# A change to a kernel

A Trainium2 kernel in raw Bass. Each change is traced through the code before it is run; then its result is given, and at the end why.

## The inputs

From the reference program:

~~~python
kernel_name = 'mk_dlrm_tower_d1_rec_r8_ca6f78'
~~~

The reference program's inputs, by name, type and shape:

~~~text
r_dense_features: float32 [2048, 128]
ids: int32 [2048, 26]
tbl_0: float32 [1000, 128]
tbl_1: float32 [12500, 128]
tbl_2: float32 [1250, 128]
tbl_3: float32 [125000, 128]
tbl_4: float32 [1250, 128]
tbl_5: float32 [1250, 128]
tbl_6: float32 [1250, 128]
tbl_7: float32 [1000, 128]
tbl_8: float32 [1000, 128]
tbl_9: float32 [12500, 128]
tbl_10: float32 [1000, 128]
tbl_11: float32 [1250, 128]
tbl_12: float32 [1250, 128]
tbl_13: float32 [1250, 128]
tbl_14: float32 [1250, 128]
tbl_15: float32 [1000, 128]
tbl_16: float32 [1250, 128]
tbl_17: float32 [12500, 128]
tbl_18: float32 [12500, 128]
tbl_19: float32 [1250, 128]
tbl_20: float32 [1250, 128]
tbl_21: float32 [1250, 128]
tbl_22: float32 [1000, 128]
tbl_23: float32 [1000, 128]
tbl_24: float32 [1250, 128]
tbl_25: float32 [1250, 128]
W_top1: float32 [607, 512]
b_top1: float32 [512]
W_top2: float32 [512, 256]
b_top2: float32 [256]
W_top3: float32 [256, 1]
~~~

## The kernel

This version passes the check below.

~~~python
from contextlib import ExitStack
import concourse.bass as bass
from concourse import mybir
F32 = mybir.dt.float32
F32R = mybir.dt.float32r
I32 = mybir.dt.int32
ALU = mybir.AluOpType
ACT = mybir.ActivationFunctionType
P = 128
D = 128
QUAD = 32
J = P // QUAD
BANK = 512
BLOCK = 4
E_RING = 10
X_SLOTS = 2
HOT_RING = 4
GATHER_GROUP = 4
HOT_TABLES = [7, 7, 7, 7]
ONE_HOT_ROWS = 1000
ALONE = 0
GROUPS = [4, 4, 4, 4]
def runs(positions):
    out = []
    for i, x in enumerate(positions):
        if out and x == out[-1][1] + out[-1][2]:
            out[-1][2] += 1
        else:
            out.append([i, x, 1])
    return out
def dlrm_kernel(nc, dense, ids, id_columns, tables, w1, b1, w2, b2, w3, out):
    B = dense.shape[0]
    TILES = B // P
    F = len(tables)
    V = F + 1
    PAIRS = V * (V - 1) // 2
    N1, N2 = w2.shape
    M1, M2 = N1 // P, N2 // P
    CH = 3
    PC = PAIRS // CH
    assert PC * CH == PAIRS and PC <= P and sum(GROUPS) == TILES and B == P * TILES
    hot = [f for f in range(F) if tables[f].shape[0] == ONE_HOT_ROWS]
    KR = 125
    KC = ONE_HOT_ROWS // KR
    NH = max(HOT_TABLES)
    BLOCKS = TILES // BLOCK
    assert len(hot) >= NH == HOT_TABLES[0] and len(HOT_TABLES) == BLOCKS
    units = [(n, i) for n in range(BLOCKS) for i in range(HOT_TABLES[n])]
    units_to = [sum(HOT_TABLES[:n]) for n in range(BLOCKS + 1)]
    UNITS = len(units)
    FIRST = units_to[1]
    members = []
    for t in range(TILES):
        arrive = [0] + [f + 1 for f in range(F) if f not in hot[:HOT_TABLES[t // BLOCK]]]
        members.append([arrive[g:g + GATHER_GROUP] for g in range(0, len(arrive), GATHER_GROUP)])
    group_at = [sum(len(m) for m in members[:t]) for t in range(TILES)]
    ring_rows = [0] * E_RING
    gathers_by = []
    for k, m in enumerate(m for tile in members for m in tile):
        ring_rows[k % E_RING] += len(m) - (0 in m)
        gathers_by.append(ring_rows[k % E_RING])
    XW = P * V
    PAD = QUAD - V
    first_pair = [g * (V - 1) - g * (g - 1) // 2 for g in range(V)]
    g_first = [sum(GROUPS[:g]) for g in range(len(GROUPS))]
    g_last = [g_first[g] + GROUPS[g] - 1 for g in range(len(GROUPS))]
    group_of = [g for g, w in enumerate(GROUPS) for _ in range(w)]
    STEPS = UNITS * KC
    def steps_before(t):
        n, k = divmod(t, BLOCK)
        here, then = units_to[min(n + 1, BLOCKS)] * KC, units_to[min(n + 2, BLOCKS)] * KC
        return here + (then - here) * k // BLOCK
    BURSTS = 4
    FILLS = [range(r, min(r + J, V - 1)) for r in range(0, V - 1, J)]
    rows_of = lambda g: [("rows", g, r) for r in FILLS]
    pairs_of = lambda g: [("pairs", g, c) for c in range(CH)]
    layer1_of = lambda g: [("layer1", g, m) for m in range(M1)]
    layer2_of = lambda g: [("layer2", g, m) for m in range(M2)]
    layer3_of = lambda g: [("layer3", g, 0)]
    after = {(t, i): [] for t in range(TILES) for i in range(BURSTS)}
    before = {t: [] for t in range(TILES + 1)}
    for g, e in enumerate(g_last):
        left = TILES - 1 - e
        if left >= 4:
            after[e + 1, 0] += rows_of(g)[:4]
            after[e + 1, 1] += rows_of(g)[4:]
            after[e + 1, 2] += pairs_of(g)[:1]
            after[e + 1, 3] += pairs_of(g)[1:]
            if left > 4:
                places = [(e + 2, 0), (e + 2, 2), (e + 3, 0), (e + 3, 2), (e + 4, 0), (e + 4, 2), (e + 5, 3)]
            else:
                places = [(e + 2, 0), (e + 2, 1), (e + 2, 2), (e + 2, 3), (e + 3, 1), (e + 3, 2), (e + 3, 3)]
            for place, part in zip(places, layer1_of(g) + layer2_of(g) + layer3_of(g)):
                after[place].append(part)
        else:
            before[e + 1] += rows_of(g) + pairs_of(g) + layer1_of(g) + layer2_of(g) + layer3_of(g)
    def mixed(picks, others):
        out = []
        for n, piece in enumerate(others):
            out += [piece] + picks[len(picks) * n // len(others):len(picks) * (n + 1) // len(others)]
        return out if others else list(picks)
    def steps_after(t, i):
        s0, s1 = steps_before(t), steps_before(t + 1)
        return min(s1, s0 - (-(s1 - s0) // BURSTS) * (i + 1))
    def between(t, i):
        picks = [("pick", t, s) for s in range(steps_after(t, i - 1), steps_after(t, i))]
        turns = [("turn", t + 1, g) for g in range(2 * i, 2 * i + 2)
                 if t + 1 < TILES - ALONE and g < len(members[t + 1])]
        return mixed(picks, mixed(after[t, i], turns))
    def at_first():
        out = []
        for s in range(steps_before(0)):
            out.append(("pick", 0, s))
            out += [("turn", 0, g) for g in range(len(members[0]))
                    if s + 1 == steps_before(0) * (4 * len(members[0]) + 6 * (g + 1)) // (10 * len(members[0]))]
        return out
    def at_start_of(t):
        return before[t] + [("turn", t, g) for g in range(len(members[t]) if TILES - ALONE <= t < TILES else 0)]
    use_at = {}
    for t in range(TILES + 1):
        for piece in before[t] + [x for i in range(BURSTS) for x in after.get((t, i), [])]:
            use_at[piece] = len(use_at)
    ctx = ExitStack()
    with ctx:
        def sb(name, shape, dt=F32):
            return ctx.enter_context(nc.sbuf_tensor(name, shape, dt))
        def sem(name):
            return ctx.enter_context(nc.semaphore(name))
        ident = sb("ident", [P, P])
        ids_sb = sb("ids_sb", [P, TILES * F], I32)
        row_of_i = sb("row_of_i", [P, KC], I32)
        row_of = sb("row_of", [P, KC])
        rows_in = sb("rows_in", [P, E_RING, GATHER_GROUP, D])
        vecs = sb("vecs", [P, X_SLOTS, XW + PAD])
        tab_hi = sb("tab_hi", [P, NH, KC, D], F32R)
        tab_lo = sb("tab_lo", [P, NH, KC, D], F32R)
        id_rows = sb("id_rows", [P, 2, BANK], I32)
        hots = sb("hots", [P, HOT_RING, BANK], F32R)
        picked = sb("picked", [P, 2, NH, BANK])
        gram = sb("gram", [P, V - 1, BLOCK, QUAD])
        pairs_row = sb("pairs_row", [P, J, PAIRS])
        pairs_col = sb("pairs_col", [P, CH, BLOCK, J, QUAD])
        dense_col = sb("dense_col", [P, 2, BLOCK, P])
        w1_dense = sb("w1_dense", [P, 2, N1])
        w1_pairs = sb("w1_pairs", [P, CH, N1])
        w2_sb = sb("w2_sb", [P, M1, N2])
        w3_sb = sb("w3_sb", [P, M2])
        b1_sb = sb("b1_sb", [P, M1])
        b2_sb = sb("b2_sb", [P, M2])
        h1 = sb("h1", [P, M1, BANK])
        h2 = sb("h2", [P, M2, BANK])
        y_sb = sb("y_sb", [P, TILES])
        flat = {"h1": h1[:, :, :].rearrange("p m n -> p (m n)"), "h2": h2[:, :, :].rearrange("p m n -> p (m n)"),
                "gram": gram[:, :, :, :].rearrange("p g k q -> p (g k q)"),
                "pairs_row": pairs_row[:, :, :].rearrange("p j n -> p (j n)")}
        rooms = [("h1", 0), ("h1", 1), ("h2", 0), ("gram", 0), ("gram", 1), ("gram", 2), ("pairs_row", 0)]
        stage = [flat[name][0:KR, n * KC * D:(n + 1) * KC * D] for name, n in rooms]
        turn_ps = ctx.enter_context(nc.psum_tensor("turn_ps", [P, BANK], F32))
        gram_ps = [ctx.enter_context(nc.psum_tensor(f"gram_ps{i}", [P, BANK], F32)) for i in range(2)]
        mlp_ps = [ctx.enter_context(nc.psum_tensor(f"mlp_ps{i}", [P, BANK], F32)) for i in range(2)]
        pick_ps = [ctx.enter_context(nc.psum_tensor(f"pick_ps{i}", [P, BANK], F32)) for i in range(2)]
        ids_ps = ctx.enter_context(nc.psum_tensor("ids_ps", [P, BANK], F32))
        ids_landed = sem("ids_landed")
        landed = [sem(f"landed{s}") for s in range(E_RING)]
        dense_landed = [sem(f"dense_landed{s}") for s in range(2)]
        table_landed = [sem(f"table_landed{i}") for i in range(NH)]
        id_rows_landed = [sem(f"id_rows_landed{s}") for s in range(2)]
        weights_landed = sem("weights_landed")
        ident_ready = sem("ident_ready")
        row_of_made = sem("row_of_made")
        row_of_ready = sem("row_of_ready")
        pads_zero = sem("pads_zero")
        w1_added = sem("w1_added")
        table_hi = sem("table_hi")
        table_lo = sem("table_lo")
        turned = sem("turned")
        turn_taken = sem("turn_taken")
        vecs_ready = sem("vecs_ready")
        ids_shown = sem("ids_shown")
        hot_made = sem("hot_made")
        hot_used = sem("hot_used")
        pick_taken = sem("pick_taken")
        gram_done = sem("gram_done")
        gram_taken = sem("gram_taken")
        bank_full = [sem(f"bank_full{i}") for i in range(2)]
        bank_taken = [sem(f"bank_taken{i}") for i in range(2)]
        y_stored = sem("y_stored")
        WEIGHT_LOADS = 2 + CH + 4
        block = ctx.enter_context(nc.Block())
        def wait_taken(eng, number):
            eng.wait_ge(bank_taken[number % 2], number // 2 + 1)
        def slot_vecs(t):
            return vecs[:, t % X_SLOTS, 0:XW].rearrange("p (s v) -> p s v", v=V)
        def unit_ids(u):
            n, i = units[u]
            return id_columns[hot[i]:hot[i] + 1, n * BANK:(n + 1) * BANK].to_broadcast([P, BANK])
        def units_shown(t):
            return min(UNITS, -(-min(STEPS, steps_before(t + 1) + HOT_RING) // KC))
        @block.sync
        def _(sp):
            sp.dma_start(ids_sb[:, :], ids.rearrange("(p t) f -> p (t f)", t=TILES)).then_inc(ids_landed, 16)
            def load_dense(t):
                k = group_at[t]
                if k >= E_RING:
                    sp.wait_ge(turned, k - E_RING + 1)
                sp.dma_start(rows_in[:, k % E_RING, 0, :],
                             dense.rearrange("(p t) d -> t p d", t=TILES)[t]).then_inc(dense_landed[t % 2], 16)
            def load_ids(u):
                if u >= 2 and u - 2 < FIRST:
                    sp.wait_ge(hot_made, KC * (u - 1))
                elif u >= 2:
                    sp.wait_ge(ids_shown, u - 2 - FIRST + 1)
                sp.dma_start(id_rows[:, u % 2, :], unit_ids(u)).then_inc(id_rows_landed[u % 2], 16)
            def load_table(i):
                sp.dma_start(stage[i], tables[hot[i]].rearrange("(p c) d -> p (c d)", c=KC)
                             ).then_inc(table_landed[i], 16)
            load_table(0)
            load_ids(0)
            load_ids(1)
            load_table(1)
            load_dense(0)
            for i in range(2, NH):
                load_table(i)
            load_dense(1)
            sp.dma_start(w1_dense[:, 0, :], w1[0:D, :]).then_inc(weights_landed, 16)
            sp.dma_start(w1_dense[:, 1, :], w1[D + PAIRS:2 * D + PAIRS, :]).then_inc(weights_landed, 16)
            for c in range(CH):
                sp.dma_start(w1_pairs[0:PC, c, :], w1[D + c * PC:D + (c + 1) * PC, :]).then_inc(weights_landed, 16)
            sp.dma_start(w2_sb[:, :, :], w2.rearrange("(k p) n -> p k n", p=P)).then_inc(weights_landed, 16)
            sp.dma_start(w3_sb[:, :], w3.rearrange("(k p) n -> p (k n)", p=P),
                         allow_slow_non_contiguous=True).then_inc(weights_landed, 16)
            sp.dma_start(b1_sb[:, :], b1.rearrange("(k p) -> p k", p=P),
                         allow_slow_non_contiguous=True).then_inc(weights_landed, 16)
            sp.dma_start(b2_sb[:, :], b2.rearrange("(k p) -> p k", p=P),
                         allow_slow_non_contiguous=True).then_inc(weights_landed, 16)
            for u in range(2, FIRST):
                load_ids(u)
            u = units_to[1]
            for t in range(TILES):
                while u < units_shown(t):
                    load_ids(u)
                    u += 1
                if t + 2 < TILES:
                    load_dense(t + 2)
            wait_taken(sp, use_at["layer3", len(GROUPS) - 1, 0])
            sp.dma_start(out.rearrange("(p t) n -> p (t n)", t=TILES), y_sb[:, :]).then_inc(y_stored, 16)
            sp.wait_ge(y_stored, 16)
        @block.gpsimd
        def _(pool):
            nc.gpsimd.memset(ident[:, :], 0.0).then_inc(row_of_made, 1)
            pool.wait_ge(row_of_made, 1)
            nc.gpsimd.affine_select(out=ident[:, :], in_=ident[:, :], compare_op=ALU.not_equal, fill=1.0, base=0,
                                    pattern=[[-1, P]], channel_multiplier=1).then_inc(ident_ready, 1)
            nc.gpsimd.iota(row_of_i[:, :], [[1, KC]], base=0, channel_multiplier=KC).then_inc(row_of_made, 1)
            pool.wait_ge(ids_landed, 16)
            for t in range(TILES):
                for g, group in enumerate(members[t]):
                    k = group_at[t] + g
                    if k >= E_RING:
                        pool.wait_ge(turned, k - E_RING + 1)
                    for i, pos in enumerate(group):
                        if pos == 0:
                            continue
                        f = pos - 1
                        nc.gpsimd.indirect_dma_start(
                            rows_in[:, k % E_RING, i, :], None, tables[f],
                            bass.IndirectOffsetOnAxis(ap=ids_sb[:, t * F + f:t * F + f + 1], axis=0),
                        ).then_inc(landed[k % E_RING], 16)
        @block.tensor
        def _(pe):
            def take_bank(number):
                if number >= 2:
                    wait_taken(pe, number - 2)
                return number % 2
            def turn(t, g):
                k = group_at[t] + g
                pe.wait_ge(landed[k % E_RING], 16 * gathers_by[k])
                if g == 0:
                    pe.wait_ge(dense_landed[t % 2], 16 * (t // 2 + 1))
                if k >= 1:
                    pe.wait_ge(turn_taken, k)
                for i in range(len(members[t][g])):
                    mm = nc.tensor.transpose(turn_ps[:, i * P:(i + 1) * P],
                                             rows_in[:, k % E_RING, i, :], ident[:, :])
                mm.then_inc(turned, 1)
            def pick(s):
                u, c = divmod(s, KC)
                i = units[u][1]
                if u < NH and c == 0:
                    pe.wait_ge(table_lo, i + 1)
                    pe.wait_ge(table_hi, i + 1)
                if c == 0 and u >= 2:
                    pe.wait_ge(pick_taken, u - 1)
                pe.wait_ge(hot_made, s + 1)
                nc.tensor.matmul(pick_ps[u % 2][:, :], tab_hi[0:KR, i, c, :], hots[0:KR, s % HOT_RING, :],
                                 start=(c == 0), stop=False)
                nc.tensor.matmul(pick_ps[u % 2][:, :], tab_lo[0:KR, i, c, :], hots[0:KR, s % HOT_RING, :],
                                 start=False, stop=(c == KC - 1)).then_inc(hot_used, 1)
            def products(t, i):
                flat = vecs[:, t % X_SLOTS, :]
                h, q0 = divmod(i * QUAD // BURSTS, QUAD // 2)
                if i == 0:
                    pe.wait_ge(vecs_ready, t + 1)
                if t >= 1 and q0 == 0:
                    pe.wait_ge(gram_taken, 2 * (t - 1) + h + 1)
                for q in range(q0, q0 + QUAD // BURSTS):
                    for j in range(J):
                        s = QUAD * j + QUAD // 2 * h + q
                        mm = nc.tensor.matmul(gram_ps[h][QUAD * j:QUAD * (j + 1), q * V:(q + 1) * V],
                                              flat[:, s * V:s * V + QUAD], flat[:, s * V:(s + 1) * V],
                                              start=True, stop=True)
                if q == QUAD // 2 - 1:
                    mm.then_inc(gram_done, 1)
            def rows(g, fill):
                w = GROUPS[g] * QUAD
                if fill[0] == 0:
                    pe.wait_ge(gram_taken, 2 * (g_last[g] + 1))
                b = take_bank(use_at["rows", g, fill])
                for i, f in enumerate(fill):
                    mm = nc.tensor.transpose(mlp_ps[b][0:w, i * P:(i + 1) * P],
                                             gram[:, f, 0:GROUPS[g], :].rearrange("p k q -> p (k q)"), ident[:, :])
                mm.then_inc(bank_full[b], 1)
            def pairs(g, c):
                w = GROUPS[g] * QUAD
                if c == 0:
                    wait_taken(pe, use_at["rows", g, FILLS[-1]])
                b = take_bank(use_at["pairs", g, c])
                for j in range(J):
                    mm = nc.tensor.transpose(mlp_ps[b][0:PC, j * w:(j + 1) * w],
                                             pairs_row[0:w, j, c * PC:(c + 1) * PC], ident[0:w, 0:w])
                mm.then_inc(bank_full[b], 1)
            def layer1(g, m):
                n = GROUPS[g] * P
                if g == 0 and m == 0:
                    pe.wait_ge(w1_added, 1)
                    pe.wait_ge(weights_landed, 16 * WEIGHT_LOADS)
                if m == 0:
                    pe.wait_ge(vecs_ready, g_last[g] + 1)
                    wait_taken(pe, use_at["pairs", g, CH - 1])
                b = take_bank(use_at["layer1", g, m])
                nc.tensor.matmul(mlp_ps[b][:, 0:n], w1_dense[:, 0, m * P:(m + 1) * P],
                                 dense_col[:, g % 2, 0:GROUPS[g], :].rearrange("p k s -> p (k s)"),
                                 start=True, stop=False)
                for c in range(CH):
                    mm = nc.tensor.matmul(
                        mlp_ps[b][:, 0:n], w1_pairs[0:PC, c, m * P:(m + 1) * P],
                        pairs_col[0:PC, c, 0:GROUPS[g], :, :].rearrange("p k j q -> p (k j q)"),
                        start=False, stop=(c == CH - 1))
                mm.then_inc(bank_full[b], 1)
            def layer2(g, m):
                n = GROUPS[g] * P
                b = take_bank(use_at["layer2", g, m])
                for k in range(M1):
                    wait_taken(pe, use_at["layer1", g, k])
                    mm = nc.tensor.matmul(mlp_ps[b][:, 0:n], w2_sb[:, k, m * P:(m + 1) * P], h1[:, k, 0:n],
                                          start=(k == 0), stop=(k == M1 - 1))
                mm.then_inc(bank_full[b], 1)
            def layer3(g, _):
                b = take_bank(use_at["layer3", g, 0])
                for m in range(M2):
                    wait_taken(pe, use_at["layer2", g, m])
                for k in range(GROUPS[g]):
                    for m in range(M2):
                        mm = nc.tensor.matmul(mlp_ps[b][:, k:k + 1], h2[:, m, k * P:(k + 1) * P], w3_sb[:, m:m + 1],
                                              start=(m == 0), stop=(m == M2 - 1))
                mm.then_inc(bank_full[b], 1)
            share = {"pick": lambda t, s: pick(s), "turn": turn, "rows": rows, "pairs": pairs, "layer1": layer1,
                     "layer2": layer2, "layer3": layer3}
            pe.wait_ge(ident_ready, 1)
            pe.wait_ge(pads_zero, X_SLOTS)
            for name, x, y in at_first():
                share[name](x, y)
            for t in range(TILES):
                for name, x, y in at_start_of(t):
                    share[name](x, y)
                for i in range(BURSTS):
                    products(t, i)
                    for name, x, y in between(t, i):
                        share[name](x, y)
            for name, x, y in at_start_of(TILES):
                share[name](x, y)
        @block.vector
        def _(dve):
            def bank_ready(number):
                dve.wait_ge(bank_full[number % 2], number // 2 + 1)
                return number % 2
            def low_half(i):
                dve.wait_ge(table_landed[i], 16)
                dve.wait_ge(table_hi, i + 1)
                nc.vector.tensor_tensor(tab_lo[0:KR, i, :, :].rearrange("p c d -> p (c d)"), stage[i],
                                        tab_hi[0:KR, i, :, :].rearrange("p c d -> p (c d)"),
                                        ALU.subtract).then_inc(table_lo, 1)
            def hot(s):
                u, c = divmod(s, KC)
                if c == 0:
                    if u < FIRST:
                        dve.wait_ge(id_rows_landed[u % 2], 16 * (u // 2 + 1))
                    else:
                        dve.wait_ge(ids_shown, u - FIRST + 1)
                if c == HOT_RING and u + 1 < NH:
                    low_half(u + 1)
                if s >= HOT_RING:
                    dve.wait_ge(hot_used, s - HOT_RING + 1)
                nc.vector.tensor_scalar(hots[0:KR, s % HOT_RING, :], (id_rows[:, u % 2, :] if u < FIRST else ids_ps[:, :])[0:KR, :], row_of[0:KR, c:c + 1], None,
                                        ALU.is_equal).then_inc(hot_made, 1)
            def take_products(t, h):
                g = group_of[t]
                k = t - g_first[g]
                dve.wait_ge(gram_done, 2 * t + h + 1)
                nc.vector.tensor_copy(
                    gram[:, :, k, QUAD // 2 * h:QUAD // 2 * (h + 1)].rearrange("p g q -> p q g"),
                    gram_ps[h][:, 0:QUAD // 2 * V].rearrange("p (q g) -> p q g", g=V)[:, :, 0:V - 1],
                ).then_inc(gram_taken, 1)
            def rows(g, fill):
                w = GROUPS[g] * QUAD
                b = bank_ready(use_at["rows", g, fill])
                for i, f in enumerate(fill):
                    src = mlp_ps[b][0:w, i * P:(i + 1) * P].rearrange("p (j v) -> p j v", j=J)
                    op = nc.vector.tensor_copy(
                        pairs_row[0:w, :, first_pair[f]:first_pair[f] + V - 1 - f], src[:, :, f + 1:V])
                op.then_inc(bank_taken[b], 1)
            def pairs(g, c):
                w = GROUPS[g]
                b = bank_ready(use_at["pairs", g, c])
                nc.vector.tensor_copy(
                    pairs_col[0:PC, c, 0:w, :, :].rearrange("p k j q -> p j k q"),
                    mlp_ps[b][0:PC, 0:J * w * QUAD].rearrange("p (j k q) -> p j k q", j=J, q=QUAD),
                ).then_inc(bank_taken[b], 1)
            def pick(t, s):
                if s + HOT_RING < STEPS:
                    hot(s + HOT_RING)
            share = {"pick": pick, "rows": rows, "pairs": pairs}
            def do_share(pieces):
                for name, x, y in pieces:
                    if name in share:
                        share[name](x, y)
            for s in range(X_SLOTS):
                nc.vector.memset(vecs[:, s, XW:XW + PAD], 0.0).then_inc(pads_zero, 1)
            dve.wait_ge(row_of_made, 2)
            nc.vector.tensor_copy(row_of[:, :], row_of_i[:, :]).then_inc(row_of_ready, 1)
            dve.wait_ge(row_of_ready, 1)
            low_half(0)
            for s in range(HOT_RING):
                hot(s)
            do_share(at_first())
            dve.wait_ge(weights_landed, 16 * WEIGHT_LOADS)
            nc.vector.tensor_tensor(w1_dense[:, 0, :], w1_dense[:, 0, :], w1_dense[:, 1, :],
                                    ALU.add).then_inc(w1_added, 1)
            for t in range(TILES):
                do_share(at_start_of(t))
                for i in range(BURSTS):
                    do_share(between(t, i))
                    if (i + 1) % (BURSTS // 2) == 0:
                        take_products(t, i // (BURSTS // 2))
            do_share(at_start_of(TILES))
        @block.scalar
        def _(act):
            def high_half(i):
                act.wait_ge(table_landed[i], 16)
                nc.scalar.copy(tab_hi[0:KR, i, :, :].rearrange("p c d -> p (c d)"), stage[i]).then_inc(table_hi, 1)
            def show_ids(u):
                act.wait_ge(id_rows_landed[u % 2], 16 * (u // 2 + 1))
                act.wait_ge(hot_made, KC * u)
                nc.scalar.copy(ids_ps[:, :], id_rows[:, u % 2, :]).then_inc(ids_shown, 1)
            def take_pick(u):
                n, i = units[u]
                act.wait_ge(hot_used, KC * (u + 1))
                if n >= 2:
                    act.wait_ge(vecs_ready, BLOCK * (n - 1))
                nc.scalar.copy(picked[:, n % 2, i, :], pick_ps[u % 2][:, :]).then_inc(pick_taken, 1)
            def pick(t, s):
                ahead = s + HOT_RING
                u, c = divmod(s, KC)
                if ahead % KC == 0 and FIRST * KC <= ahead < STEPS:
                    show_ids(ahead // KC)
                if c == KC - 1:
                    take_pick(u)
                    if u < FIRST - 1:
                        place_picked(0, range(u, u + 1))
                if c == 0 and u + 2 < NH:
                    high_half(u + 2)
            def take_turned(t, g):
                g_of, slot = group_of[t], slot_vecs(t)
                if t >= X_SLOTS and g == 0:
                    act.wait_ge(gram_done, 2 * (t - X_SLOTS + 1))
                act.wait_ge(turned, group_at[t] + g + 1)
                if g == 0:
                    nc.scalar.copy(dense_col[:, g_of % 2, t - g_first[g_of], :], turn_ps[:, 0:P])
                for i, pos, n in runs(members[t][g]):
                    op = nc.scalar.copy(slot[:, :, pos:pos + n].rearrange("p s v -> p v s"),
                                        turn_ps[:, i * P:(i + n) * P].rearrange("p (v s) -> p v s", v=n))
                op.then_inc(turn_taken, 1)
            def place_picked(t, which):
                n, k = divmod(t, BLOCK)
                if not which:
                    return
                act.wait_ge(pick_taken, units_to[n] + which[-1] + 1)
                for i, pos, m in runs([hot[i] + 1 for i in which]):
                    i += which[0]
                    op = nc.scalar.copy(slot_vecs(t)[:, :, pos:pos + m].rearrange("p s v -> p v s"),
                                        picked[:, n % 2, i:i + m, k * P:(k + 1) * P])
                if which[-1] == HOT_TABLES[n] - 1:
                    op.then_inc(vecs_ready, 1)
            def bank_ready(number):
                act.wait_ge(bank_full[number % 2], number // 2 + 1)
                return number % 2
            def layer1(g, m):
                n = GROUPS[g] * P
                if g == 0 and m == 0:
                    act.wait_ge(table_lo, NH)
                    act.wait_ge(weights_landed, 16 * WEIGHT_LOADS)
                b = bank_ready(use_at["layer1", g, m])
                nc.scalar.activation(h1[:, m, 0:n], mlp_ps[b][:, 0:n], ACT.Relu,
                                     bias=b1_sb[:, m:m + 1]).then_inc(bank_taken[b], 1)
            def layer2(g, m):
                n = GROUPS[g] * P
                b = bank_ready(use_at["layer2", g, m])
                nc.scalar.activation(h2[:, m, 0:n], mlp_ps[b][:, 0:n], ACT.Relu,
                                     bias=b2_sb[:, m:m + 1]).then_inc(bank_taken[b], 1)
            def layer3(g, _):
                b = bank_ready(use_at["layer3", g, 0])
                nc.scalar.copy(y_sb[:, g_first[g]:g_first[g] + GROUPS[g]],
                               mlp_ps[b][:, 0:GROUPS[g]]).then_inc(bank_taken[b], 1)
            share = {"pick": pick, "turn": take_turned, "layer1": layer1, "layer2": layer2, "layer3": layer3}
            def do_share(pieces):
                for name, x, y in pieces:
                    if name in share:
                        share[name](x, y)
            high_half(0)
            high_half(1)
            do_share(at_first())
            place_picked(0, range(FIRST - 1, FIRST))
            for t in range(TILES):
                do_share(at_start_of(t))
                if TILES - ALONE <= t:
                    place_picked(t, range(HOT_TABLES[-1]))
                placed = 0
                for i in range(BURSTS):
                    do_share(between(t, i))
                    if i >= BURSTS - 2 and t + 1 < TILES - ALONE:
                        n, k = divmod(t + 1, BLOCK)
                        done = HOT_TABLES[n] if k else steps_after(t, i) // KC - units_to[n]
                        place_picked(t + 1, range(placed, done))
                        placed = done
            do_share(at_start_of(TILES))
def kernel(**inputs):
    import numpy as np
    import concourse.bacc as bacc
    from concourse.bass_utils import run_bass_kernel_spmd
    nc = bacc.Bacc("TRN2", target_bir_lowering=False, num_devices=1)
    arrays = {}
    def dram_in(name, a):
        a = np.ascontiguousarray(a)
        arrays[name] = a
        return nc.dram_tensor(name, a.shape, mybir.dt.from_np(a.dtype), kind="ExternalInput").ap()
    ids = np.asarray(inputs["ids"])
    B, F = ids.shape
    tiles = B // P
    dense = dram_in("dense", inputs["r_dense_features"])
    ids_ap = dram_in("ids", ids)
    id_columns = dram_in("id_columns", ids.reshape(P, tiles, F).transpose(2, 1, 0).reshape(F, B))
    tables = [dram_in(f"tbl_{f}", inputs[f"tbl_{f}"]) for f in range(F)]
    weights = [dram_in(n, inputs[n]) for n in ("W_top1", "b_top1", "W_top2", "b_top2", "W_top3")]
    out = nc.dram_tensor("y", (B, 1), F32, kind="ExternalOutput").ap()
    dlrm_kernel(nc, dense, ids_ap, id_columns, tables, *weights, out)
    r = run_bass_kernel_spmd(nc, [arrays], core_ids=[0])
    return r.results[0]["y"]
~~~

## The check

Each version is built for the chip and then run in the instruction-level simulator with its race detector on. The run must end, and the outputs must be finite and agree with the reference within bounds. A version can fail by a data race, a semaphore race, a deadlock, NaN or inf, wrong values, a read of memory that it has not written, or a refusal by the build. The simulator fills memory that was never written with NaN and refuses most reads of bytes that still belong to an earlier tile. The race detector takes semaphore waits and drains, with what follows from them, as order. Queue order serves between TensorE's matmuls and transposes, except in the row-tile case below; on another engine it does not order a compute instruction's write after an earlier compute instruction's read, whatever the distance. It also counts as data races, when nothing orders them, two engines on one PSUM bank and 32-partition quadrant, reads included; two matmuls from different row tiles of one tiling mode into one bank and quadrant; and two Pool instructions in which different Q7 cores both read or both write the same 16 partitions, the cores being counted from each operand's start partition. A wait on an engine's compute instruction covers its earlier compute instructions. Most reads of SBUF or PSUM bytes last written under another tensor's name are refused, padding included.

## Change 1, to the kernel above

~~~diff
--- before.py
+++ after.py
@@ -19,7 +19,7 @@
 HOT_TABLES = [7, 7, 7, 7]
 ONE_HOT_ROWS = 1000
 ALONE = 0
-GROUPS = [4, 4, 4, 4]
+GROUPS = [4, 4, 4, 2, 2]
 def runs(positions):
     out = []
     for i, x in enumerate(positions):
@@ -70,7 +70,13 @@
         n, k = divmod(t, BLOCK)
         here, then = units_to[min(n + 1, BLOCKS)] * KC, units_to[min(n + 2, BLOCKS)] * KC
         return here + (then - here) * k // BLOCK
+    def mixed(picks, others):
+        out = []
+        for n, piece in enumerate(others):
+            out += [piece] + picks[-(-len(picks) * n // len(others)):-(-len(picks) * (n + 1) // len(others))]
+        return out if others else list(picks)
     BURSTS = 4
+    TURN_AFTER = [0, 1, 2, 2, 3]
     FILLS = [range(r, min(r + J, V - 1)) for r in range(0, V - 1, J)]
     rows_of = lambda g: [("rows", g, r) for r in FILLS]
     pairs_of = lambda g: [("pairs", g, c) for c in range(CH)]
@@ -79,33 +85,30 @@
     layer3_of = lambda g: [("layer3", g, 0)]
     after = {(t, i): [] for t in range(TILES) for i in range(BURSTS)}
     before = {t: [] for t in range(TILES + 1)}
-    for g, e in enumerate(g_last):
-        left = TILES - 1 - e
-        if left >= 4:
-            after[e + 1, 0] += rows_of(g)[:4]
-            after[e + 1, 1] += rows_of(g)[4:]
-            after[e + 1, 2] += pairs_of(g)[:1]
-            after[e + 1, 3] += pairs_of(g)[1:]
-            if left > 4:
-                places = [(e + 2, 0), (e + 2, 2), (e + 3, 0), (e + 3, 2), (e + 4, 0), (e + 4, 2), (e + 5, 3)]
+    late = {part: [] for part in ("layer1", "layer2", "layer3")}
+    for g, e in enumerate(g_last[:-1]):
+        after[e + 1, 0] += rows_of(g)[:4]
+        after[e + 1, 1] += rows_of(g)[4:]
+        after[e + 1, 2] += pairs_of(g)[:1]
+        after[e + 1, 3] += pairs_of(g)[1:]
+        layers = layer1_of(g) + layer2_of(g) + layer3_of(g)
+        start, end = BURSTS * (e + 2), BURSTS * (g_last[g + 1] + 1) + 2
+        for n, part in enumerate(layers):
+            t, i = divmod(start + (end - start) * n // len(layers), BURSTS)
+            if t < TILES:
+                after[t, i].append(part)
             else:
-                places = [(e + 2, 0), (e + 2, 1), (e + 2, 2), (e + 2, 3), (e + 3, 1), (e + 3, 2), (e + 3, 3)]
-            for place, part in zip(places, layer1_of(g) + layer2_of(g) + layer3_of(g)):
-                after[place].append(part)
-        else:
-            before[e + 1] += rows_of(g) + pairs_of(g) + layer1_of(g) + layer2_of(g) + layer3_of(g)
-    def mixed(picks, others):
-        out = []
-        for n, piece in enumerate(others):
-            out += [piece] + picks[len(picks) * n // len(others):len(picks) * (n + 1) // len(others)]
-        return out if others else list(picks)
+                late[part[0]].append(part)
+    g = len(GROUPS) - 1
+    before[TILES] = (mixed(late["layer1"], rows_of(g)) + mixed(late["layer2"], pairs_of(g))
+                     + mixed(late["layer3"], layer1_of(g)) + layer2_of(g) + layer3_of(g))
     def steps_after(t, i):
         s0, s1 = steps_before(t), steps_before(t + 1)
         return min(s1, s0 - (-(s1 - s0) // BURSTS) * (i + 1))
     def between(t, i):
         picks = [("pick", t, s) for s in range(steps_after(t, i - 1), steps_after(t, i))]
-        turns = [("turn", t + 1, g) for g in range(2 * i, 2 * i + 2)
-                 if t + 1 < TILES - ALONE and g < len(members[t + 1])]
+        turns = [("turn", t + 1, g) for g in range(len(members[t + 1])) if TURN_AFTER[g] == i
+                 ] if t + 1 < TILES - ALONE else []
         return mixed(picks, mixed(after[t, i], turns))
     def at_first():
         out = []
@@ -140,7 +143,7 @@
         gram = sb("gram", [P, V - 1, BLOCK, QUAD])
         pairs_row = sb("pairs_row", [P, J, PAIRS])
         pairs_col = sb("pairs_col", [P, CH, BLOCK, J, QUAD])
-        dense_col = sb("dense_col", [P, 2, BLOCK, P])
+        dense_col = sb("dense_col", [P, 3, BLOCK, P])
         w1_dense = sb("w1_dense", [P, 2, N1])
         w1_pairs = sb("w1_pairs", [P, CH, N1])
         w2_sb = sb("w2_sb", [P, M1, N2])
@@ -339,7 +342,7 @@
                     wait_taken(pe, use_at["pairs", g, CH - 1])
                 b = take_bank(use_at["layer1", g, m])
                 nc.tensor.matmul(mlp_ps[b][:, 0:n], w1_dense[:, 0, m * P:(m + 1) * P],
-                                 dense_col[:, g % 2, 0:GROUPS[g], :].rearrange("p k s -> p (k s)"),
+                                 dense_col[:, g % 3, 0:GROUPS[g], :].rearrange("p k s -> p (k s)"),
                                  start=True, stop=False)
                 for c in range(CH):
                     mm = nc.tensor.matmul(
@@ -485,7 +488,7 @@
                     act.wait_ge(gram_done, 2 * (t - X_SLOTS + 1))
                 act.wait_ge(turned, group_at[t] + g + 1)
                 if g == 0:
-                    nc.scalar.copy(dense_col[:, g_of % 2, t - g_first[g_of], :], turn_ps[:, 0:P])
+                    nc.scalar.copy(dense_col[:, g_of % 3, t - g_first[g_of], :], turn_ps[:, 0:P])
                 for i, pos, n in runs(members[t][g]):
                     op = nc.scalar.copy(slot[:, :, pos:pos + n].rearrange("p s v -> p v s"),
                                         turn_ps[:, i * P:(i + n) * P].rearrange("p (v s) -> p v s", v=n))
~~~

### Trace

Step 1. The hunks in order.
- `GROUPS` becomes `[4, 4, 4, 2, 2]`, so `g_first` = 0,4,8,12,14 and `g_last` = 3,7,11,13,15.
- `mixed` moves up and its slices round up. `TURN_AFTER = [0, 1, 2, 2, 3]` is new.
- The placement of rows, pairs and layers is rewritten, with a `late` store and a mixed `before[TILES]`.
- `between` takes its turns from `TURN_AFTER`, which moves writes of `vecs` and uses of `turn_ps`.
- `dense_col` gets three slots, indexed `g % 3` in PE `layer1` and ACT `take_turned`.

Step 2. Sizes. `rooms` and the assertions bound V: three gram rooms of 1024 need V >= 25, `PC <= P` gives V <= 28, and V = 26 gives 325 pairs, not divisible by 3. V = 27 gives PAIRS = 351, PC = 117, `arrive` of 20 entries and 5 groups per tile, which matches five `TURN_AFTER` entries (V = 25 also gives 5 groups). Seven old `places`, with h1 holding two rooms and h2 one, give M1 = 4, M2 = 2. KC = 8, FIRST = 7, UNITS = 28.

Step 3. Does SBUF still hold? Bytes per partition: ident 512, ids_sb 1664, row_of pair 64, rows_in 20480, vecs 27688, tab_hi and tab_lo 57344, id_rows 4096, hots 8192, picked 28672, gram 13312, pairs_row 5616, pairs_col 6144, dense_col 6144, w1_dense 4096, w1_pairs 6144, w2 4096, small weights 32, h1 8192, h2 4096, y 64. The total is 206648. The Trainium skill's SBUF page gives about 208 KiB usable, so about 6,100 bytes remain.

Step 4. Placement by hand. Group 0: start 20, end 34, so layers fall on 20,22,...,32, that is (5,0) to (8,0). Group 1: 36 to 48, (9,0) to (12,0). Group 2: start 52, end 58, giving 52,52,53,54,55,56,57; layer3 is at (14,1). Group 3: start 60, end 66, giving 60,60,61,62,63, then 64 and 65 go late: layer2(3,1) and layer3(3). Then `before[16]` is rows(4), pairs 0, layer2(3,1), pairs 1, 2, layer1(4,0), layer3(3), layer1(4,1..3), layer2(4), layer3(4).

Step 5. Is h1 overwritten early? ACT layer1(4,0) follows ACT layer2(3,1) on the same queue, which waited on `bank_full` for PE's last h1 read of group 3. For h2, ACT layer3(3) precedes layer2(4,0) and waited likewise. Earlier groups keep that order: layer2(2) ends at (14,0), layer1(3) starts at (15,0).

Step 6. pairs_col: DVE pairs(4,0) waits on `bank_full` of a PE transpose issued after layer1(3,3) at (15,2), and a wait on that covers earlier PE instructions. gram: DVE rows(3) at tile 14, bursts 0 and 1, precede `take_products(14, 0)` after burst 1. Both close.

Step 7. dense_col: group 4 uses slot 1, last read by layer1(1) around tile 10; the write in take_turned(14,0) is in tile 13 and waits on `turned`, raised by a later PE transpose. Group 3 reuses slot 0, read by tile 6. With w = 64, `pairs` transposes [64,117] against `ident[0:64, 0:64]`, all from partition 0. Legal.

Step 8. The late turn. Who tells PE that `vecs` of tile t+1 is complete? Products waits `pe.wait_ge(vecs_ready, t + 1)` at burst 0, and the only increment is in `place_picked`: `if which[-1] == HOT_TABLES[n] - 1: op.then_inc(vecs_ready, 1)`. That call sits in ACT's loop under `if i >= BURSTS - 2 and t + 1 < TILES - ALONE`, with `done = HOT_TABLES[n] if k else ...`. The diff leaves these lines alone.

For t = 0: t+1 = 1, n = 0, k = 1, so at i = 2 done = 7. `place_picked(1, range(0, 7))` runs after `between(0, 2)` and raises vecs_ready to 2. At i = 3 the range is 7 to 7 and returns at `if not which`.

Under the old list, group 4 was turned at burst 2, before that increment. Now `TURN_AFTER[4] == 3` puts `("turn", 1, 4)` in `between(0, 3)`. So ACT executes take_turned(1,4), which writes `slot[:, :, pos:pos + n]`, after the increment that announced the tile.

Step 9. Can another wait order that write before products(1,0)? PE issues in between(0,3): turn(1,4), then picks. steps_before(0) = 56 and steps_before(1) = 70; bursts end at 60, 64, 68, 70, so the picks are s = 68 and 69, with u = 8 and c = 4, 5. They wait only on `hot_made` 69 and 70, from DVE. The `pick_taken` wait needs c == 0. DVE's hot(68) and hot(69) wait on `hot_used` from PE, not on this ACT copy. The next wait on `turn_taken` is in turn(2,0), in between(1,0), after products(1,0). Nothing closes the question: PE's matmuls on `flat[:, s * V:s * V + QUAD]` and the ACT copy into the same slot are unordered.

Step 10. A middle and a late tile. t = 3: k = 0, steps 98 to 112, burst ends 102, 106, 110, 112; at i = 2 done = 110 // 8 - 7 = 6, and the seventh arrives at i = 3 after turn(4,4). Tiles with k = 0 are therefore ordered. t = 12: no picks remain, PE issues turn(13,4), pairs(2,1), pairs(2,2), whose `take_bank` waits look at DVE reads only. products(13,0) races again. Tiles with k = 1, 2, 3 are exposed.

Step 11. Deadlock check: the three engines walk the same lists, so the new rounding moves PE, DVE and ACT pieces together. A pick with c == 0 needs `pick_taken` u - 1, raised from an earlier list position, and turn(t+1,4) needs only `turn_taken` of the previous turn. `t + 1 < TILES - ALONE ... else []` is evaluated before `members[16]`. No cycle appears.

Step 12. Forecast. Space, placement, h1, h2, pairs_col and dense_col hold. The fault is the premature `vecs_ready`: from tile 1 on, the last turned group enters `vecs` with no order against products. The slot-1 columns of that group are also unwritten before tile 1, so in an unlucky schedule a read of memory that it has not written could be refused, but the missing order exists on every schedule. A data race is expected.

Verdict before the run: it fails with a data race (chance of passing: 4 in 100).

### Result

The version failed with a data race.

~~~text
RaceCondition: Single-core race (core 0)
WRITE(vecs) without proper synchronization with prior op READ(vecs) which is PE instruction #309, but this WRITE is only synchronized with PE instructions through #304.
Prior Instruction I-1574 :  PE Matmult wait:S[gram_taken]>=1 out=[dt.float32@gram_ps0_set:[[512, 32], [1, 27]]] in=[dt.float32@vecs_set+3461:[[6922, 128], [1, 27]], dt.float32@vecs_set+3461:[[6922, 128], [1, 32]]] start_tensor_calc=True stop_tensor_calc=True tile_size=(128, 32) tile_position=(0, 0) 
Current Instruction I-5794 : ACT TensorCopy wait:S[turned]>=10 out=[dt.float32@vecs_set+3482:[[6922, 128], [1, 2], [27, 128]]] in=[dt.float32@turn_ps_set:[[512, 128], [1, 256]]] 
~~~

## Trying a fix

Step 8 found this fault. `S[turned]>=10` is ACT's wait in take_turned(1,4), whose copy writes `vecs`; the prior PE read, #309, is a products matmul of tile 1, admitted by an early `vecs_ready`. That increment has to follow the turn in burst 3, also for tiles with k = 2 and 3.

~~~diff
--- before.py
+++ after.py
@@ -543,5 +543,5 @@
                     if i >= BURSTS - 2 and t + 1 < TILES - ALONE:
                         n, k = divmod(t + 1, BLOCK)
-                        done = HOT_TABLES[n] if k else steps_after(t, i) // KC - units_to[n]
+                        done = HOT_TABLES[n] - (i < BURSTS - 1) if k else steps_after(t, i) // KC - units_to[n]
                         place_picked(t + 1, range(placed, done))
                         placed = done
~~~

For k > 0, burst 2 now places six tables and burst 3 the seventh, after take_turned(t+1,4), so `vecs_ready` covers every write. Each tile still gives one increment. For k = 0, burst 2 already ends at six. PE needs the count only at its next burst 0, and ACT's pieces before it depend on PE work already issued, so no cycle appears. The remaining risk is a fault in the new layer placement that the race hid. Chance of passing: 89 in 100.

The patched version passed the check.

The run confirms that `done = HOT_TABLES[n] - (i < BURSTS - 1)` cures the race in the simulator; the patched version was not run on a chip. `TURN_AFTER` stays. The cost is that the seventh table's placement leaves burst 2 for k > 0. A PE wait on `turn_taken` in `products` would be another place.

"PE needs the count only at its next burst 0" is false: `layer1` with m = 0 also waits on `vecs_ready`, for a count reached earlier.

## Why change 1 failed

The rule is that a compute instruction's increment covers its own instruction and the earlier compute instructions of its engine, so the one that announces a buffer has to follow its last writer, unless another wait orders that writer before the reader. It comes from the check's text. In the passing kernel `range(2 * i, 2 * i + 2)` put the turn of group 4 in burst 2, ahead of `place_picked`. The Trainium skill's overview says that engines run in parallel and that unsynced access to the same memory is a real hazard. A chip could read stale columns (not run).

The trace in hindsight. Steps 8 and 9 decided it, and they hold.

Step 11 is false in "needs only `turn_taken` of the previous turn": `turn` also waits on `landed`. Step 12 is false in "from tile 1 on, the last turned group enters `vecs` with no order": tiles 4, 8 and 12 are ordered, as step 10 found.

The build accepts the SBUF allocation, and the passing run bears out the forecast that the placement, `h1`, `h2`, `pairs_col` and `dense_col` hold. The doubt of step 12 about the unwritten columns has the same cause as the race; the order that the patched version adds removes it.

To carry over. When a change moves one writer of a buffer to a later place in an engine's list, check that the increment announcing the buffer still comes after that writer, or that another wait orders the writer before the reader, for each residue of the loop index, since here tiles starting a block stayed ordered and the others did not.
